# A change to a kernel

A Trainium2 kernel in raw Bass. Each change is traced through the code before it is run; then its result is given, and at the end why.

## The inputs

From the reference program:

~~~python
kernel_name = 'mk_pixart_resid_d1_seqx_r4_a1d9ce'
~~~

The reference program's inputs, by name, type and shape:

~~~text
x: float32 [8, 256, 256]
ctx_1024: float32 [8, 77, 256]
condB_pt: float32 [8]
_lenS2: int32 [8]
L0_xcond_W_a: float32 [256, 256]
L0_xcond_W_c: float32 [256, 512]
L0_ffn_rW1: float32 [128, 256]
L0_ffn_rb1: float32 [128]
L0_ffn_ln_g: float32 [128]
L0_ffn_ln_b: float32 [128]
L0_ffn_rW2: float32 [8, 128]
L0_ffn_rb2: float32 [8]
L0_ffn_qW: float32 [8, 256, 256]
L0_ffn_qb: float32 [8, 256]
L0_ffn_kW: float32 [8, 256, 256]
L0_ffn_kb: float32 [8, 256]
L0_ffn_vW: float32 [8, 256, 256]
L0_ffn_vb: float32 [8, 256]
L0_ffn_oW: float32 [8, 256, 256]
L0_ffn_ob: float32 [8, 256]
~~~

## The kernel

This version passes the check below. Parts that the changes do not touch are left out, as marked.

~~~python
from contextlib import ExitStack
import concourse.bass as bass
from concourse import mybir
ALU = mybir.AluOpType
ACT = mybir.ActivationFunctionType
AX = mybir.AxisListType
F32 = mybir.dt.float32
BF16 = mybir.dt.bfloat16
I32 = mybir.dt.int32
class Step:
    def __init__(self, eng, sem):
        self.eng, self.sem, self.done = eng, sem, 0
    def begin(self, turn, per):
        self.turn, self.per, self.local = turn, per, 0
    def __call__(self, ins, apart=None):
        self.local += 1
        ins.then_inc(self.sem, 1)
        self.eng.wait_ge(self.sem, self.turn * self.per + (self.done + self.local))
        if apart:
            apart(self.eng)
    def end(self, turns):
        assert self.local == self.per, self.local
        self.done += turns * self.per
def pixart_block(nc, x, ctx_e, ctx_t, p_t, src_len, waT, wcT, rw1T, rb1, ln_g, ln_b, rw2T, rb2,
                 qwT, kwT, qkb, vwT, vb, owT, ob, out):
    B, S, E = x.shape
    L = ctx_e.shape[1]
    NE = qwT.shape[0]
    R = rw1T.shape[1]
    H = 16
    D = E // H
    P = 128
    TT = S // P
    KT = E // P
    NT = B * TT
    G = 4
    NG = H // G
    V1 = D + 1
    KR = 6 * D
    KM = KR + 2
    SCALE = float(D) ** -0.5
    WINDOW, DEV_POW, NEG, EPS = 16.0, 128.0, 1e9, 1e-5
    assert TT == 2 and KT == 2 and NG == 4 and E == H * D and NE % 2 == 0 and R == P
    NJ = NE // 2
    HP = P // D
    PARTS = (((0, 1), 0), ((0, 1), 2), ((0,), 4), ((2,), 5)), (((0, 1, 2), 0), ((0, 1), 3), ((0,), 5))
    order = [[m for run, _ in PARTS[n] for m in run] for n in range(2)]
    assert sorted(zip(*order)) == [(0, 0), (0, 1), (0, 2), (1, 0), (1, 1), (2, 0)]
    with ExitStack() as st:
        def sb(name, shape, dt=F32):
            return st.enter_context(nc.sbuf_tensor(name, shape, dt))
        def psum(name):
            return st.enter_context(nc.psum_tensor(name, [P, 512], F32))
        def sem(name):
            return st.enter_context(nc.semaphore(name))
# ... lines 56 to 111 left out
        xs = [sb(f"xs{p}", [P, KT, S]) for p in range(2)]
        wqkv = [sb(f"wqkv{p}", [P, 3, KT, E]) for p in range(2)]
        bqk = sb("bqk", [P, 2 * NE, KT])
        bv = [sb(f"bv{p}", [P, E]) for p in range(2)]
        wo = [sb(f"wo{p}", [P, KT, E]) for p in range(2)]
        x32 = [sb(f"x32{n}", [P, KT, S]) for n in range(2)]
        rest = [sb(f"rest{n}", [P, KT, S]) for n in range(2)]
        parts = [sb(f"parts{n}", [P, 3, KT, S], BF16) for n in range(2)]
        packed = [nc.dram_tensor(f"packed{n}", (3, P, KT * S), BF16).ap() for n in range(2)]
        Qp = [sb(f"Qp{p}", [KM, H, S], BF16) for p in range(2)]
        Kp = [sb(f"Kp{p}", [KM, H, S], BF16) for p in range(2)]
        vaug = [sb(f"vaug{p}", [P, TT, H, V1]) for p in range(2)]
        negm = [sb(f"negm{p}", [P, TT, G]) for p in range(2)]
        mhl = [sb(f"mhl{p}", [P, TT, 2 * G], BF16) for p in range(2)]
        mT = [sb(f"mT{p}", [2 * G, S], BF16) for p in range(2)]
        NP_ = 4
        pexp = [sb(f"pexp{n}", [P, TT, S]) for n in range(NP_)]
        oun = sb("oun", [P, NG, S])
        rcp = sb("rcp", [P, TT, H])
        rgt = sb("rgt", [P, TT, H])
        onm = sb("onm", [P, TT, H, D])
        onT = sb("onT", [P, KT, S])
        NS = 3
        S_BANK, BACK = (0, 1, 2, 1), (4, 2, 4, 2)
        psS = [psum(f"psS{n}") for n in range(NS)]
        psT = [psum(f"psT{n}") for n in range(2)]
        psV = psum("psV")
        psM = [psum("psA"), psum("psB")]
        bank_a, bank_b, bank_c, bank_d = (psS[0], psS[1]), (psS[2], psT[0]), (psT[1], psV), (psM[0], psM[1])
        x_in, const_in, bc_in = sem("x_in"), sem("const_in"), sem("bc_in")
        enc_in = [sem(f"enc_in{q}") for q in range(2)]
        w_in = [sem(f"w_in{p}") for p in range(2)]
        wo_in, mrow_in, stored = sem("wo_in"), sem("mrow_in"), sem("stored")
        xs_in = [sem(f"xs_in{p}") for p in range(2)]
        ident_made, iota_made, pool_step = sem("ident_made"), sem("iota_made"), sem("pool_step")
        dve_step = sem("dve_step")
        masks_made, gauss_arg, gauss_made = sem("masks_made"), sem("gauss_arg"), sem("gauss_made")
        waenc_ps, waenc_made = sem("waenc_ps"), sem("waenc_made")
        var_made, rstd_made = sem("var_made"), sem("rstd_made")
        hn_made, hnT_ps, hnT_made = sem("hn_made"), sem("hnT_ps"), sem("hnT_made")
        score_ps, smax_made, sexp_made = sem("score_ps"), sem("smax_made"), sem("sexp_made")
        al_made, alT_ps, alT_made = sem("al_made"), sem("alT_ps"), sem("alT_made")
        cx_ps, cx_made, co_ps, tanh_made = sem("cx_ps"), sem("cx_made"), sem("co_ps"), sem("tanh_made")
        rh_ps, rh_made, rhT_ps, rhT_made, lg_ps = (sem("rh_ps"), sem("rh_made"), sem("rhT_ps"),
                                                   sem("rhT_made"), sem("lg_ps"))
        lsub_made, lexp_made, gt_made, gT_ps, gT_made, ob_ps, ob_added = (
            sem("lsub_made"), sem("lexp_made"), sem("gt_made"), sem("gT_ps"), sem("gT_made"),
            sem("ob_ps"), sem("ob_added"))
        xT_kept = sem("xT_kept")
        s_ps, max_made, t_ps, exp_made = sem("s_ps"), sem("max_made"), sem("t_ps"), sem("exp_made")
        pv_ps, oun_made = sem("pv_ps"), sem("oun_made")
        misc_ps = [sem("miscA_ps"), sem("miscB_ps")]
        misc_free = [sem("miscA_free"), sem("miscB_free")]
        mhi_made, mhl_made = sem("mhi_made"), sem("mhl_made")
        rcp_made, rgt_made = sem("rcp_made"), sem("rgt_made")
        t1_ps, onm_made, t2_ps, onT_made = sem("t1_ps"), sem("onm_made"), sem("t2_ps"), sem("onT_made")
        hi_made, mid_made, rest_made = sem("hi_made"), sem("mid_made"), sem("rest_made")
        split_made = sem("split_made")
        parts_out, slots_in = sem("parts_out"), sem("slots_in")
        EXTRAS = [[[], [("m", 1, 1)], [("t1", 0, 0)], [("t1", 1, 1)]],
                  [[], [("m", 2, 1), ("t2", 0, 0)], [("o", 0, 1)], []],
                  [[("pq", 0, 0)], [("m", 3, 1)], [], [("pk", 0, 0)]],
                  [[], [("m", 0, 1)], [("v", 0, 0)], []]]
        ROW = [e for quarter in EXTRAS for step in quarter for e in step]
        UNITS = NE * B
        def unit_of(what, g, row):
            return row + {"pq": 2, "pk": 2, "v": 1, "t1": -1, "t2": -1, "o": -1}.get(
                what, 1 if (what, g) == ("m", 0) else 0)
        BEFORE = [("pq", 0, 0), ("pk", 0, 0), ("v", 0, 0), ("pq", 0, 1), ("pk", 0, 1), ("m", 0, 0)]
        bank_of = {(w, g): b for w, g, b in ROW}
        per_row = [sum(b == n for _, _, b in ROW) for n in range(2)]
        ordinal, used = {}, [0, 0]
        for w, g, u in BEFORE + [(w, g, unit_of(w, g, row)) for row in range(UNITS + 1) for w, g, _ in ROW]:
            if 0 <= u < UNITS and (w, g, u) not in ordinal:
                ordinal[(w, g, u)] = used[bank_of[(w, g)]]
                used[bank_of[(w, g)]] += 1
        def use(what, g, u):
            b = bank_of[(what, g)]
            if isinstance(u, int):
                return b, ordinal[(what, g, u)]
            some = 4
            return b, u * per_row[b] + (ordinal[(what, g, some)] - some * per_row[b])
        def bank_written(eng, what, g, u):
            b, n = use(what, g, u)
            eng.wait_ge(misc_ps[b], n + 1)
            return psM[b], misc_free[b]
        def open_bank(pe, what, g, u):
            b, n = use(what, g, u)
            if not (isinstance(n, int) and n == 0):
                pe.wait_ge(misc_free[b], n)
            return psM[b], misc_ps[b]
        def emptied(eng, what, g, u):
            b, n = use(what, g, u)
            eng.wait_ge(misc_free[b], n + 1)
        def rows(eng, quarter):
            quarter(0, 0, 0)
            quarter(0, 1, 0)
            def two_rows(u):
                for n in range(2, 10):
                    if not (isinstance(u, int) and u + n // 4 >= UNITS):
                        quarter(u + n // 4, n % 4, n // 4 % 2)
            with eng.Fori(0, UNITS // 2 - 1) as i:
                two_rows(2 * i)
            two_rows(UNITS - 2)
        def there(u):
            return not isinstance(u, int) or 0 <= u < UNITS
        MIDDLE = [(2, 2), (3, 1)]
        SLOTS_IN = 16 * sum(len(runs) for runs in PARTS)
        S_AHEAD = [(2, 0), (3, 0), (0, 1), (1, 1)]
        block = st.enter_context(nc.Block())
        carried = [0]
        def apart(eng):
            carried[0] += 1
            c = carried[0] % 8
            if eng.engine == nc.vector.engine:
                eng.memset(carry[:, c:c + 1], 0.0)
            else:
                eng.tensor_tensor(carry[:, 8 + c:9 + c], mhalf[:, 0:1], mhalf[:, 0:1], ALU.mult)
        @block.sync
        def _(sp):
            sp.dma_start(acc[:], x.rearrange("b (t p) e -> p (b t) e", p=P)).then_inc(x_in, 16)
            sp.dma_start(pt[:], p_t.partition_broadcast(P)).then_inc(bc_in, 16)
            sp.dma_start(len_i[:], src_len.partition_broadcast(P)).then_inc(bc_in, 16)
            for dst, src in ((encT, ctx_t.rearrange("(k p) n -> p k n", p=P)),
                             (wa, waT.rearrange("(k p) n -> p k n", p=P)),
                             (wc, wcT.rearrange("(k p) n -> p k n", p=P)),
                             (rw1, rw1T.rearrange("(k p) n -> p k n", p=P)),
                             (rw2, rw2T), (obr, ob), (bqk, qkb),
                             (rb1_b, rb1.partition_broadcast(P)), (lng_b, ln_g.partition_broadcast(P)),
                             (lnb_b, ln_b.partition_broadcast(P)), (rb2_b, rb2.partition_broadcast(P))):
                sp.dma_start(dst[:], src).then_inc(const_in, 16)
            for q in range(2):
                sp.dma_start(enc[q][:], ctx_e[q]).then_inc(enc_in[q], 16)
            with sp.Fori(1, B // 2) as i:
                for q in range(2):
                    sp.wait_ge(cx_ps, 2 * i + (q - 1))
                    sp.dma_start(enc[q][:], ctx_e[2 * i + q]).then_inc(enc_in[q], 16)
            def load_qkv(p, jo):
                e = 2 * jo + p
                for n, w in enumerate((qwT, kwT, vwT)):
                    sp.dma_start(wqkv[p][:, n], w[e].rearrange("(k p) o -> p k o", p=P)).then_inc(w_in[p], 16)
                sp.dma_start(bv[p][:], vb[e].partition_broadcast(P)).then_inc(w_in[p], 16)
            def load_o(p, jo):
                sp.dma_start(wo[p][:], owT[2 * jo + p].rearrange("(k p) o -> p k o", p=P)).then_inc(wo_in, 16)
            def load_x(p, b):
                sp.dma_start(xs[p][:], xT[:, b]).then_inc(xs_in[p], 16)
            def send_max(p, g, u):
                emptied(sp, "m", g, u)
                n = 4 * u + g
                if not (isinstance(n, int) and n == 0):
                    sp.wait_ge(mrow_in, 16 * n)
                sp.dma_start(Qp[p][KR:KM, G * g:G * g + G, :], mT[g % 2][:]).then_inc(mrow_in, 16)
            def parts_to_dram(n, low, u):
                if low:
                    sp.wait_ge(split_made, 2 * u + n + 1)
                    sp.dma_start(packed[n][1:3].rearrange("m p f -> p m f"),
                                 parts[n][:, 1:3].rearrange("p m k s -> p m (k s)")).then_inc(parts_out, 16)
                else:
                    sp.wait_ge(hi_made, 2 * u + n + 1)
                    sp.dma_start(packed[n][0], parts[n][:, 0].rearrange("p k s -> p (k s)")).then_inc(parts_out, 16)
            def slots_from_dram(n, p, u):
                for run, at in PARTS[n]:
                    sp.dma_start((Qp, Kp)[n][p][D * at:D * at + D * len(run)].rearrange("p h s -> p (h s)"),
                                 packed[n][run[0]:run[0] + len(run)].rearrange("m (r h) f -> (m r) (h f)", r=D)
                                 ).then_inc(slots_in, 16)
            def before_slots(u):
                sp.wait_ge(parts_out, 64 * u + 64)
                if not (isinstance(u, int) and u < 2):
                    sp.wait_ge(t_ps, H * u - H)
            for p in range(2):
                load_qkv(p, 0)
                load_o(p, 0)
            sp.wait_ge(wo_in, 32)
            sp.wait_ge(xT_kept, B)
            load_x(0, 0)
            load_x(1, 0)
            for u in range(2):
                for n in range(2):
                    parts_to_dram(n, False, u)
                for n in range(2):
                    parts_to_dram(n, True, u)
                if u == 0:
                    before_slots(0)
                    for n in (1, 0):
                        slots_from_dram(n, 0, 0)
                    sp.wait_ge(slots_in, SLOTS_IN)
            send_max(0, 0, 0)
            def row(jo, b, p):
                u = 2 * b + (2 * B * jo + p)
                first, last = (isinstance(b, int) and b == n for n in (0, B - 1))
                if first and p == 1 and jo > 0:
                    sp.wait_ge(wo_in, 32 * (jo + 1))
                one_more = not (last and p == 1 and jo + 1 == NJ)
                two_more = not (last and jo + 1 == NJ)
                if one_more:
                    before_slots(u + 1)
                    slots_from_dram(1, 1 - p, u + 1)
                send_max(p, 1, u)
                if one_more:
                    slots_from_dram(0, 1 - p, u + 1)
                if last and jo + 1 < NJ:
                    load_qkv(p, jo + 1)
                if two_more:
                    load_x(p, 0 if last else b + 1)
                send_max(p, 2, u)
                send_max(p, 3, u)
                if two_more:
                    sp.wait_ge(slots_in, SLOTS_IN * u + 2 * SLOTS_IN)
                    for n in range(2):
                        parts_to_dram(n, False, u + 2)
                if one_more:
                    send_max(1 - p, 0, u + 1)
                if two_more:
                    for n in range(2):
                        parts_to_dram(n, True, u + 2)
                if last and p == 1 and jo + 1 < NJ:
                    emptied(sp, "o", 0, u - 1)
                    load_o(0, jo + 1)
                if first and p == 0 and jo > 0:
                    emptied(sp, "o", 0, u - 1)
                    load_o(1, jo)
            for jo in range(NJ):
                for p in range(2):
                    row(jo, 0, p)
                with sp.Fori(1, B - 1) as b:
                    for p in range(2):
                        row(jo, b, p)
                for p in range(2):
                    row(jo, B - 1, p)
            emptied(sp, "o", 0, UNITS - 1)
            sp.dma_start(out.rearrange("b (t p) e -> p (b t) e", p=P), acc[:]).then_inc(stored, 16)
            sp.wait_ge(stored, 16)
            for p in range(2):
                sp.wait_ge(xs_in[p], 8 * UNITS)
            sp.wait_ge(mrow_in, 16 * NG * UNITS)
            sp.wait_ge(parts_out, 64 * UNITS)
            sp.wait_ge(slots_in, SLOTS_IN * UNITS)
        @block.gpsimd
        def _(pool):
            own = Step(pool, pool_step)
            own.begin(0, 3)
            own(pool.memset(ident[:], 0.0))
            own(pool.affine_select(out=ident[:], in_=ident[:], compare_op=ALU.not_equal, fill=1.0, base=0,
                                   pattern=[[-1, P]], channel_multiplier=1))
            pool.tensor_copy(ident_bf[:], ident[:]).then_inc(ident_made, 1)
            pool.iota(idx[:], pattern=[[1, L]], base=0, channel_multiplier=0,
                      allow_small_or_imprecise_dtypes=True).then_inc(iota_made, 1)
            pool.iota(rank[:], pattern=[[-1, NE]], base=NE, channel_multiplier=0,
                      allow_small_or_imprecise_dtypes=True).then_inc(iota_made, 1)
            for p in range(2):
                pool.memset(vaug[p][:, :, :, D:V1], 1.0)
            own(pool.memset(mhalf[:], -0.5))
            own.end(1)
            with pool.Fori(0, B // 2) as i:
                for n in range(3):
                    for q in range(2):
                        pool.wait_ge(var_made, 6 * i + (2 * n + q + 1))
                        pool.tensor_tensor(rstd[q][:], veps[q][:], mhalf[:], ALU.pow).then_inc(rstd_made, 1)
            def unit(u):
                for n in range(2):
                    pool.wait_ge(hi_made, 2 * u + n + 1)
                    pool.tensor_tensor(rest[n][:], x32[n][:], parts[n][:, 0], ALU.subtract).then_inc(rest_made, 1)
                for n in range(2):
                    pool.wait_ge(mid_made, 2 * u + n + 1)
                    pool.tensor_tensor(parts[n][:, 2], rest[n][:], parts[n][:, 1],
                                       ALU.subtract).then_inc(split_made, 1)
            for u in range(2):
                unit(u)
            with pool.Fori(2, UNITS) as u:
                unit(u)
        @block.tensor
        def _(pe):
            pe.wait_ge(ident_made, 1)
            pe.wait_ge(const_in, 16 * 11)
            half = B * L // 2
            for m in range(KT):
                for c in range(2):
                    for k in range(KT):
                        mm = pe.matmul(psS[0][:, 0:half] if (m, c) == (0, 0) else
                                       [psS[1], psS[2], psT[0]][2 * m + c - 1][:, 0:half],
                                       wa[:, k, m * P:m * P + P], encT[:, k, c * half:c * half + half],
                                       start=(k == 0), stop=(k == KT - 1))
                    mm.then_inc(waenc_ps, 1)
            pe.wait_ge(waenc_made, 4)
            def turn(q):
                for k in range(KT):
                    for t in range(TT):
                        mm = pe.transpose(bank_a[q][:, k * S + t * P:k * S + t * P + P],
                                          hn[q][:, t, k * P:k * P + P], ident[:])
                mm.then_inc(hnT_ps, 1)
            with pe.Fori(0, B // 2) as i:
                for q in range(2):
                    pe.wait_ge(hn_made, 4 * i + (q + 1))
# ... lines 405 to 418 left out
                for q in range(2):
                    pe.wait_ge(alT_made, 2 * i + (q + 1))
                    pe.wait_ge(enc_in[q], 16 * i + 16)
                    for k in range(KT):
                        mm = pe.matmul(bank_c[q][:, k * S:k * S + S], enc[q][:, k * P:k * P + P], alT[q][:],
                                       start=True, stop=True)
                    mm.then_inc(cx_ps, 1)
                for q in range(2):
# ... lines 427 to 448 left out
                for q in range(2):
                    pe.wait_ge(rhT_made, 2 * i + (q + 1))
                    for t in range(TT):
                        mm = pe.matmul(bank_c[q][:, t * NE:t * NE + NE], rhT[q][:, t * P:t * P + P], rw2[:],
                                       start=True, stop=True)
                    mm.then_inc(lg_ps, 1)
            pe.wait_ge(gt_made, 1)
# ... lines 456 to 460 left out
            for b in range(B):
                if b > 1:
                    pe.wait_ge(ob_added, b - 1)
                for t in range(TT):
                    mm = pe.matmul(psM[b % 2][:, t * E:t * E + E], gT[:, TT * b + t, :], obr[:],
                                   start=True, stop=True)
                mm.then_inc(ob_ps, 1)
            pe.wait_ge(ob_added, B)
            def project(what, n, p, u):
                ps, written = open_bank(pe, what, 0, u)
                for m in range(2):
                    for k in range(KT):
                        c = slice(m * P, m * P + P)
                        mm = (pe.matmul(ps[:, m * S:m * S + S], wqkv[p][:, n, k, c], xT[:, u % (2 * B) // 2, k, :],
                                        start=(k == 0), stop=(k == KT - 1)) if n < 2 else
                              pe.matmul(ps[:, m * E:m * E + E], xs[p][:, k, c], wqkv[p][:, n, k, :],
                                        start=(k == 0), stop=(k == KT - 1)))
                mm.then_inc(written, 1)
            def turn_max(g, u):
                pe.wait_ge(mhl_made, 4 * u + g + 1)
                ps, written = open_bank(pe, "m", g, u)
                for t in range(TT):
                    mm = pe.transpose(ps[:].bitcast(BF16)[0:2 * G, t * P:t * P + P], mhl[g % 2][:, t, :], ident_bf[:])
                mm.then_inc(written, 1)
            def scores(p, g, j, u):
                h = G * g + j
                if h == 0:
                    pe.wait_ge(slots_in, SLOTS_IN * u + SLOTS_IN)
                n = H * u + h
                if not (isinstance(n, int) and n < BACK[j]):
                    pe.wait_ge(max_made, n - BACK[j] + 1)
                for t in range(TT):
                    mm = pe.matmul(psS[S_BANK[j]][:, t * S:t * S + S], Qp[p][0:KR, h, t * P:t * P + P],
                                   Kp[p][0:KR, h, :], start=True, stop=True)
                mm.then_inc(s_ps, 1)
            def scores_T(p, h, u):
                n = H * u + h
                if not (isinstance(n, int) and n < 2):
                    pe.wait_ge(exp_made, n - 1)
                for k in range(TT):
                    mm = pe.matmul(psT[h % 2][:, k * S:k * S + S], Kp[p][0:KM, h, k * P:k * P + P],
                                   Qp[p][0:KM, h, :], start=True, stop=True)
                mm.then_inc(t_ps, 1)
            def values(p, h, u):
                g, j = h // G, h % G
                if h == 0:
                    emptied(pe, "v", 0, u)
                if j == 0 and not (isinstance(u, int) and NG * u + g == 0):
                    pe.wait_ge(oun_made, NG * u + g)
                pe.wait_ge(exp_made, H * u + h + 1)
                for k in range(TT):
# ... lines 512 to 516 left out
            def by_token(t, u):
                pe.wait_ge(oun_made, NG * u + NG)
                ps, written = open_bank(pe, "t1", t, u)
                for g in range(NG):
                    mm = pe.transpose(ps[:, g * P:g * P + P], oun[:, g, t * P:t * P + P], ident[:])
                mm.then_inc(written, 1)
            def by_width(u):
                for t in range(TT):
                    emptied(pe, "t1", t, u)
                ps, written = open_bank(pe, "t2", 0, u)
                for k in range(KT):
                    for t in range(TT):
                        mm = pe.transpose(ps[:, k * S + t * P:k * S + t * P + P],
                                          onm[:, t, k * H // KT:(k + 1) * H // KT, :].rearrange("p h d -> p (h d)"),
                                          ident[:])
                mm.then_inc(written, 1)
            def output(p, u):
                emptied(pe, "t2", 0, u)
                ps, written = open_bank(pe, "o", 0, u)
                for t in range(TT):
                    for k in range(KT):
                        mm = pe.matmul(ps[:, t * E:t * E + E], onT[:, k, t * P:t * P + P], wo[p][:, k, :],
                                       start=(k == 0), stop=(k == KT - 1))
                mm.then_inc(written, 1)
            def extra(what, g, p, u):
                if what == "m":
                    turn_max(g, u)
                elif what == "t1":
                    by_token(g, u)
                elif what == "t2":
                    by_width(u)
                elif what == "o":
                    output(p, u)
                else:
                    if what == "pq":
                        pe.wait_ge(w_in[p], 64 * (u // (2 * B)) + 64)
                    elif what == "v":
                        pe.wait_ge(xs_in[p], 8 * (u - p) + 16)
                    project(what, {"pq": 0, "pk": 1, "v": 2}[what], p, u)
            extra("pq", 0, 0, 0)
            extra("pk", 0, 0, 0)
            extra("v", 0, 0, 0)
            extra("pq", 0, 1, 1)
            extra("pk", 0, 1, 1)
            for j in range(G):
                scores(0, 0, j, 0)
            turn_max(0, 0)
            for j in range(G):
                scores(0, 1, j, 0)
            def quarter(u, g, p):
                sg, du = S_AHEAD[g]
                pe.wait_ge(mrow_in, 16 * NG * u + 16 * (g + 1))
                for j in range(G):
                    if there(u + du):
                        scores((p + du) % 2, sg, j, u + du)
                    h = G * g + j
                    scores_T(p, h, u)
                    if j != 2:
                        if h >= 2:
                            values(p, h - 2, u)
                        elif there(u - 1):
                            values(1 - p, H + h - 2, u - 1)
                    for what, eg, _ in EXTRAS[g][j]:
                        v = unit_of(what, eg, u)
                        if there(v):
                            extra(what, eg, (p + unit_of(what, eg, 0)) % 2, v)
                    if j == 2:
                        values(p, h - 2, u)
            rows(pe, quarter)
            values(1, H - 2, UNITS - 1)
            values(1, H - 1, UNITS - 1)
            for what, eg in (("t1", 0), ("t1", 1), ("t2", 0), ("o", 0)):
                extra(what, eg, 1, UNITS - 1)
        @block.scalar
        def _(act):
# ... lines 592 to 599 left out
            def flat(a):
                return a[:].rearrange("p k s -> p (k s)")
            with act.Fori(0, B // 2) as i:
                for q in range(2):
                    act.wait_ge(hnT_ps, 4 * i + (q + 1))
# ... lines 605 to 631 left out
            for n in range(4):
                last = act.activation(gT[:, 4 * n:4 * n + 4, :].rearrange("p a b -> p (a b)"),
                                      [psS[0], psS[1], psS[2], psT[0]][n][0:NE, :], ACT.Copy)
            last.then_inc(gT_made, 1)
            def keep_max(g, u):
                ps, free = bank_written(act, "m", g, u)
                act.activation(mT[g % 2][:], ps[:].bitcast(BF16)[0:2 * G, 0:S], ACT.Copy).then_inc(free, 1)
            def middle(n, u):
                act.wait_ge(rest_made, 2 * u + n + 1)
                act.activation(parts[n][:, 1], rest[n][:], ACT.Copy).then_inc(mid_made, 1)
# ... lines 642 to 645 left out
            def undivided(g, u):
                act.wait_ge(pv_ps, NG * u + g + 1)
                act.activation(oun[:, g, :], psV[:, (g % 2) * S:(g % 2) * S + S], ACT.Copy).then_inc(oun_made, 1)
            def keep_on(u):
                ps, free = bank_written(act, "t2", 0, u)
                act.activation(onT[:].rearrange("p k s -> p (k s)"), ps[:], ACT.Copy).then_inc(free, 1)
            def quarter(u, g, p):
                for j in range(G):
                    h = G * g + j
                    act.wait_ge(t_ps, H * u + h + 1)
                    act.activation(pexp[h % NP_][:].rearrange("p k s -> p (k s)"), psT[h % 2][:],
                                   ACT.Exp, scale=SCALE).then_inc(exp_made, 1)
                    if j == 1:
                        if g > 0:
                            undivided(g - 1, u)
                        elif there(u - 1):
                            undivided(NG - 1, u - 1)
                    if there(u + 2) and (g, j) in MIDDLE:
                        middle(MIDDLE.index((g, j)), u + 2)
                    for what, eg, _ in EXTRAS[g][j]:
                        v = unit_of(what, eg, u)
                        if there(v):
                            if what == "m":
                                keep_max(eg, v)
                            elif what == "t2":
                                keep_on(v)
            rows(act, quarter)
            undivided(NG - 1, UNITS - 1)
            keep_on(UNITS - 1)
        @block.vector
        def _(dve):
# ... lines 677 to 683 left out
            own(dve.tensor_scalar(w_start[:], pt[:], -WINDOW, 0.0, ALU.add, ALU.max))
            own(dve.tensor_scalar(w_end[:], pt[:], WINDOW, None, ALU.add))
            own(dve.tensor_copy(len_f[:], len_i[:]))
            own(dve.tensor_tensor(w_end[:], w_end[:], len_f[:], ALU.min))
            idx_b = idx[:].unsqueeze(1).to_broadcast([P, B, L])
            def per_batch(a):
                return a[:].unsqueeze(2).to_broadcast([P, B, L])
# ... lines 691 to 700 left out
            def stats_of(tiles, q):
                for t in range(TT):
                    last = dve.bn_stats(stats[q][:, t, :], tiles[t])
                own(last, apart)
                for t in range(TT):
                    last = dve.bn_aggr(mv[q][:, t, :], stats[q][:, t, :])
                own(last)
                dve.tensor_scalar(veps[q][:], mv[q][:, :, 1], EPS, None, ALU.add).then_inc(var_made, 1)
            def normalise(dst, tiles, n, i, q):
                dve.wait_ge(rstd_made, 6 * i + (2 * n + q + 1))
                for t in range(TT):
                    last = dve.tensor_scalar(dst[:, t, :], tiles[t], mv[q][:, t, 0:1], rstd[q][:, t:t + 1],
                                             ALU.subtract, ALU.mult)
                return last
            with dve.Fori(0, B // 2) as i:
                own.begin(i, 32)
                tiles = [[acc[:, TT * (2 * i + q) + t, :] for t in range(TT)] for q in range(2)]
# ... lines 718 to 723 left out
                for q in range(2):
# ... lines 725 to 729 left out
                    own(dve.tensor_tensor(sc[q][:], sc[q][:], fb_, ALU.add))
                    dve.tensor_reduce(smx[q][:], sc[q][:], AX.X, ALU.max, negate=True).then_inc(smax_made, 1)
                for q in range(2):
                    dve.wait_ge(sexp_made, 4 * i + (TT * q + TT))
# ... lines 734 to 749 left out
                for q in range(2):
# ... lines 751 to 753 left out
                    own(dve.tensor_tensor(rh[q][:], rh[q][:], lnb_b[:].unsqueeze(1).to_broadcast([P, TT, R]), ALU.add))
                    dve.tensor_scalar(rh[q][:], rh[q][:], 0.0, None, ALU.max).then_inc(rh_made, 1)
                for q in range(2):
                    dve.wait_ge(lg_ps, 2 * i + (q + 1))
# ... lines 758 to 761 left out
            def per_token(a):
                return a[:].unsqueeze(2).to_broadcast([P, NT, NE])
# ... lines 764 to 771 left out
            def pick(src, top, one_hot):
                own(dve.tensor_reduce(top[:], src[:], AX.X, ALU.max))
                own(dve.tensor_tensor(eq[:], src[:], per_token(top), ALU.is_equal))
                own(dve.tensor_tensor(eq[:], eq[:], rank_b, ALU.mult))
                own(dve.tensor_reduce(r3[:], eq[:], AX.X, ALU.max))
                own(dve.tensor_tensor(one_hot[:], eq[:], per_token(r3), ALU.is_equal))
# ... lines 778 to 789 left out
            for q in range(2):
                last = dve.tensor_copy(
                    gates[:].rearrange("p (j b q t) -> p q j b t", j=NJ, b=B, q=2)[:, q],
                    gt[:].rearrange("p (b t) (j q) -> p q j b t", b=B, j=NJ)[:, q])
            own(last)
            own.end(1)
            for b in range(B):
# ... lines 797 to 800 left out
            def keep_32(what, n, u):
                ps, free = bank_written(dve, what, 0, u)
                if not (isinstance(u, int) and u == 0):
                    dve.wait_ge(split_made, 2 * u)
                    dve.wait_ge(parts_out, 64 * u)
                e = 2 * (u // (2 * B)) + u % 2
                dve.tensor_tensor(x32[n][:], ps[:].rearrange("p (k s) -> p k s", k=KT),
                                  bqk[:, bass.ds(NE * n + e, 1), :].rearrange("p o k -> p k o")
                                  .to_broadcast([P, KT, S]), ALU.add).then_inc(free, 1)
                emptied(dve, what, 0, u)
                dve.tensor_copy(parts[n][:, 0], x32[n][:]).then_inc(hi_made, 1)
            def keep_v(p, u):
                ps, free = bank_written(dve, "v", 0, u)
                dve.tensor_tensor(vaug[p][:, :, :, 0:D], ps[:].rearrange("p (t h d) -> p t h d", t=TT, h=H),
                                  bv[p][:].rearrange("p (h d) -> p h d", h=H).unsqueeze(1)
                                  .to_broadcast([P, TT, H, D]), ALU.add).then_inc(free, 1)
            def head_max(g, j, u):
                dve.wait_ge(s_ps, 16 * u + G * g + j + 1)
                dve.tensor_reduce(negm[g % 2][:, :, j], psS[S_BANK[j]][:].rearrange("p (t s) -> p t s", t=TT), AX.X,
                                  ALU.max, negate=True).then_inc(max_made, 1)
            def split_max(g, u):
                dve.wait_ge(max_made, 16 * u + G * g + G)
                dve.tensor_copy(mhl[g % 2][:, :, 0:G], negm[g % 2][:]).then_inc(mhi_made, 1)
                dve.wait_ge(mhi_made, 4 * u + g + 1)
                dve.tensor_tensor(mhl[g % 2][:, :, G:2 * G], negm[g % 2][:], mhl[g % 2][:, :, 0:G],
                                  ALU.subtract).then_inc(mhl_made, 1)
            keep_32("pq", 0, 0)
            keep_32("pk", 1, 0)
            keep_v(0, 0)
            keep_32("pq", 0, 1)
            keep_32("pk", 1, 1)
            for g in range(2):
                for j in range(G):
                    head_max(g, j, 0)
                split_max(g, 0)
            def divide(t, u):
                ps, free = bank_written(dve, "t1", t, u)
                heads = ps[:].rearrange("p (h c) -> p h c", h=H)
                dve.reciprocal(rcp[:, t, :], heads[:, :, D]).then_inc(rcp_made, 1)
                dve.wait_ge(rcp_made, 2 * u + t + 1)
                dve.tensor_scalar(rgt[:, t, :], rcp[:, t, :], gates[:, bass.ds(TT * u + t, 1)], None,
                                  ALU.mult).then_inc(rgt_made, 1)
                dve.wait_ge(rgt_made, 2 * u + t + 1)
                dve.tensor_tensor(onm[:, t], heads[:, :, 0:D],
                                  rgt[:, t, :].unsqueeze(2).to_broadcast([P, H, D]), ALU.mult).then_inc(free, 1)
            def accumulate(b, u):
                ps, free = bank_written(dve, "o", 0, u)
                a = acc[:, bass.ds(TT * b, TT), :]
                dve.tensor_tensor(a, a, ps[:].rearrange("p (t e) -> p t e", t=TT), ALU.add).then_inc(free, 1)
            def quarter(u, g, p):
                sg, du = S_AHEAD[g]
                for j in range(G):
                    if there(u + du):
                        head_max(sg, j, u + du)
                    if j == G - 1 and there(u + du):
                        split_max(sg, u + du)
                    for what, eg, _ in EXTRAS[g][j]:
                        v = unit_of(what, eg, u)
                        if there(v):
                            vp = (p + unit_of(what, eg, 0)) % 2
                            if what == "t1":
                                divide(eg, v)
                            elif what == "o":
                                accumulate((v - vp) % (2 * B) // 2, v)
                            elif what == "v":
                                keep_v(vp, v)
                            elif what == "pq":
                                keep_32("pq", 0, v)
                            elif what == "pk":
                                keep_32("pk", 1, v)
            rows(dve, quarter)
            divide(0, UNITS - 1)
            divide(1, UNITS - 1)
            accumulate(B - 1, UNITS - 1)
def kernel(**inputs):
    import numpy as np
    import concourse.bacc as bacc
    from concourse.bass_utils import run_bass_kernel_spmd
    def turned(a):
        return np.ascontiguousarray(np.swapaxes(a, -1, -2))
    def by_row(w):
        n, e_out, e_in = w.shape
        return np.ascontiguousarray(w.reshape(n, hp, kt, d, e_in).transpose(0, 4, 2, 3, 1).reshape(n, e_in, e_out))
    heads, kt = 16, 2
    i = {k: np.asarray(v) for k, v in inputs.items()}
    f = {n: i["L0_ffn_" + n] for n in ("rW1", "rb1", "ln_g", "ln_b", "rW2", "rb2", "qW", "qb", "kW", "kb",
                                       "vW", "vb", "oW", "ob")}
    ctx = i["ctx_1024"]
    d = f["qW"].shape[1] // heads
    hp = heads // kt
    arrays = {
# ... lines 892 to 896 left out
        "rw2T": turned(f["rW2"]), "rb2": f["rb2"],
        "qwT": by_row(f["qW"]), "kwT": by_row(f["kW"]),
        "qkb": np.ascontiguousarray(np.stack([f["qb"], f["kb"]]).reshape(-1, hp, kt, d)
                                    .transpose(3, 1, 0, 2).reshape(128, -1, kt)),
        "vwT": turned(f["vW"]), "vb": f["vb"], "owT": turned(f["oW"]), "ob": f["ob"],
    }
    nc = bacc.Bacc("TRN2", target_bir_lowering=False, num_devices=1)
    args = {n: nc.dram_tensor("in_" + n, a.shape, mybir.dt.from_np(a.dtype), kind="ExternalInput").ap()
            for n, a in arrays.items()}
    out = nc.dram_tensor("out_0", i["x"].shape, F32, kind="ExternalOutput").ap()
# ... lines 907 to 910 left out
~~~

## The check

Each version is built for the chip and then run in the instruction-level simulator with its race detector on. The run must end, and the outputs must be finite and agree with the reference within bounds. A version can fail by a data race, a semaphore race, a deadlock, NaN or inf, wrong values, a read of memory that it has not written, or a refusal by the build. The simulator fills memory that was never written with NaN and refuses most reads of bytes that still belong to an earlier tile. The race detector takes semaphore waits and drains, with what follows from them, as order. Queue order serves between TensorE's matmuls and transposes, except in the row-tile case below; on another engine it does not order a compute instruction's write after an earlier compute instruction's read, whatever the distance. It also counts as data races, when nothing orders them, two engines on one PSUM bank and 32-partition quadrant, reads included; two matmuls from different row tiles of one tiling mode into one bank and quadrant; and two Pool instructions in which different Q7 cores both read or both write the same 16 partitions, the cores being counted from each operand's start partition. A wait on an engine's compute instruction covers its earlier compute instructions. Most reads of SBUF or PSUM bytes last written under another tensor's name are refused, padding included.

## Change 1, to the kernel above

~~~diff
--- before.py
+++ after.py
@@ -140,7 +140,7 @@
         bank_a, bank_b, bank_c, bank_d = (psS[0], psS[1]), (psS[2], psT[0]), (psT[1], psV), (psM[0], psM[1])
         x_in, const_in, bc_in = sem("x_in"), sem("const_in"), sem("bc_in")
         enc_in = [sem(f"enc_in{q}") for q in range(2)]
-        w_in = [sem(f"w_in{p}") for p in range(2)]
+        wqk_in, wv_in = [sem(f"wqk_in{p}") for p in range(2)], [sem(f"wv_in{p}") for p in range(2)]
         wo_in, mrow_in, stored = sem("wo_in"), sem("mrow_in"), sem("stored")
         xs_in = [sem(f"xs_in{p}") for p in range(2)]
         ident_made, iota_made, pool_step = sem("ident_made"), sem("iota_made"), sem("pool_step")
@@ -168,10 +168,10 @@
         hi_made, mid_made, rest_made = sem("hi_made"), sem("mid_made"), sem("rest_made")
         split_made = sem("split_made")
         parts_out, slots_in = sem("parts_out"), sem("slots_in")
-        EXTRAS = [[[], [("m", 1, 1)], [("t1", 0, 0)], [("t1", 1, 1)]],
-                  [[], [("m", 2, 1), ("t2", 0, 0)], [("o", 0, 1)], []],
-                  [[("pq", 0, 0)], [("m", 3, 1)], [], [("pk", 0, 0)]],
-                  [[], [("m", 0, 1)], [("v", 0, 0)], []]]
+        EXTRAS = [[[], [("m", 1, 1)], [("pq", 0, 0)], [("t1", 0, 1)]],
+                  [[("t1", 1, 0)], [("m", 2, 1)], [("pk", 0, 0)], [("t2", 0, 1)]],
+                  [[], [("m", 3, 0)], [("o", 0, 1)], []],
+                  [[], [("m", 0, 0)], [("v", 0, 1)], []]]
         ROW = [e for quarter in EXTRAS for step in quarter for e in step]
         UNITS = NE * B
         def unit_of(what, g, row):
@@ -204,18 +204,18 @@
             b, n = use(what, g, u)
             eng.wait_ge(misc_free[b], n + 1)
         def rows(eng, quarter):
-            quarter(0, 0, 0)
-            quarter(0, 1, 0)
-            def two_rows(u):
-                for n in range(2, 10):
-                    if not (isinstance(u, int) and u + n // 4 >= UNITS):
-                        quarter(u + n // 4, n % 4, n // 4 % 2)
-            with eng.Fori(0, UNITS // 2 - 1) as i:
-                two_rows(2 * i)
-            two_rows(UNITS - 2)
+            def row(u, p):
+                for g in range(NG):
+                    quarter(u, g, p)
+            row(0, 0)
+            with eng.Fori(0, UNITS // 2 - 2) as i:
+                row(2 * i + 1, 1)
+                row(2 * i + 2, 0)
+            for u in range(UNITS - 3, UNITS):
+                row(u, u % 2)
         def there(u):
             return not isinstance(u, int) or 0 <= u < UNITS
-        MIDDLE = [(2, 2), (3, 1)]
+        MIDDLE = [(1, 0), (2, 1)]
         SLOTS_IN = 16 * sum(len(runs) for runs in PARTS)
         S_AHEAD = [(2, 0), (3, 0), (0, 1), (1, 1)]
         block = st.enter_context(nc.Block())
@@ -246,11 +246,13 @@
                 for q in range(2):
                     sp.wait_ge(cx_ps, 2 * i + (q - 1))
                     sp.dma_start(enc[q][:], ctx_e[2 * i + q]).then_inc(enc_in[q], 16)
-            def load_qkv(p, jo):
+            def load_qk(p, jo):
+                for n, w in enumerate((qwT, kwT)):
+                    sp.dma_start(wqkv[p][:, n], w[2 * jo + p].rearrange("(k p) o -> p k o", p=P)).then_inc(wqk_in[p], 16)
+            def load_v(p, jo):
                 e = 2 * jo + p
-                for n, w in enumerate((qwT, kwT, vwT)):
-                    sp.dma_start(wqkv[p][:, n], w[e].rearrange("(k p) o -> p k o", p=P)).then_inc(w_in[p], 16)
-                sp.dma_start(bv[p][:], vb[e].partition_broadcast(P)).then_inc(w_in[p], 16)
+                sp.dma_start(wqkv[p][:, 2], vwT[e].rearrange("(k p) o -> p k o", p=P)).then_inc(wv_in[p], 16)
+                sp.dma_start(bv[p][:], vb[e].partition_broadcast(P)).then_inc(wv_in[p], 16)
             def load_o(p, jo):
                 sp.dma_start(wo[p][:], owT[2 * jo + p].rearrange("(k p) o -> p k o", p=P)).then_inc(wo_in, 16)
             def load_x(p, b):
@@ -269,8 +271,8 @@
                 else:
                     sp.wait_ge(hi_made, 2 * u + n + 1)
                     sp.dma_start(packed[n][0], parts[n][:, 0].rearrange("p k s -> p (k s)")).then_inc(parts_out, 16)
-            def slots_from_dram(n, p, u):
-                for run, at in PARTS[n]:
+            def slots_from_dram(n, p, runs):
+                for run, at in PARTS[n][runs]:
                     sp.dma_start((Qp, Kp)[n][p][D * at:D * at + D * len(run)].rearrange("p h s -> p (h s)"),
                                  packed[n][run[0]:run[0] + len(run)].rearrange("m (r h) f -> (m r) (h f)", r=D)
                                  ).then_inc(slots_in, 16)
@@ -279,7 +281,8 @@
                 if not (isinstance(u, int) and u < 2):
                     sp.wait_ge(t_ps, H * u - H)
             for p in range(2):
-                load_qkv(p, 0)
+                load_qk(p, 0)
+                load_v(p, 0)
                 load_o(p, 0)
             sp.wait_ge(wo_in, 32)
             sp.wait_ge(xT_kept, B)
@@ -293,7 +296,7 @@
                 if u == 0:
                     before_slots(0)
                     for n in (1, 0):
-                        slots_from_dram(n, 0, 0)
+                        slots_from_dram(n, 0, slice(None))
                     sp.wait_ge(slots_in, SLOTS_IN)
             send_max(0, 0, 0)
             def row(jo, b, p):
@@ -305,25 +308,28 @@
                 two_more = not (last and jo + 1 == NJ)
                 if one_more:
                     before_slots(u + 1)
-                    slots_from_dram(1, 1 - p, u + 1)
+                    slots_from_dram(1, 1 - p, slice(0, 1))
                 send_max(p, 1, u)
                 if one_more:
-                    slots_from_dram(0, 1 - p, u + 1)
-                if last and jo + 1 < NJ:
-                    load_qkv(p, jo + 1)
+                    slots_from_dram(1, 1 - p, slice(1, None))
+                    slots_from_dram(0, 1 - p, slice(None))
+                send_max(p, 2, u)
                 if two_more:
                     load_x(p, 0 if last else b + 1)
-                send_max(p, 2, u)
+                if last and jo + 1 < NJ:
+                    load_v(p, jo + 1)
+                if jo + 1 < NJ and (isinstance(b, int) and (b, p) in ((B - 2, 1), (B - 1, 0))):
+                    load_qk(1 - p, jo + 1)
+                if two_more:
+                    sp.wait_ge(slots_in, SLOTS_IN * u + 2 * SLOTS_IN)
+                    parts_to_dram(0, False, u + 2)
+                    parts_to_dram(0, True, u + 2)
+                    parts_to_dram(1, False, u + 2)
                 send_max(p, 3, u)
                 if two_more:
-                    sp.wait_ge(slots_in, SLOTS_IN * u + 2 * SLOTS_IN)
-                    for n in range(2):
-                        parts_to_dram(n, False, u + 2)
+                    parts_to_dram(1, True, u + 2)
                 if one_more:
                     send_max(1 - p, 0, u + 1)
-                if two_more:
-                    for n in range(2):
-                        parts_to_dram(n, True, u + 2)
                 if last and p == 1 and jo + 1 < NJ:
                     emptied(sp, "o", 0, u - 1)
                     load_o(0, jo + 1)
@@ -333,11 +339,12 @@
             for jo in range(NJ):
                 for p in range(2):
                     row(jo, 0, p)
-                with sp.Fori(1, B - 1) as b:
+                with sp.Fori(1, B - 2) as b:
                     for p in range(2):
                         row(jo, b, p)
-                for p in range(2):
-                    row(jo, B - 1, p)
+                for b in (B - 2, B - 1):
+                    for p in range(2):
+                        row(jo, b, p)
             emptied(sp, "o", 0, UNITS - 1)
             sp.dma_start(out.rearrange("b (t p) e -> p (b t) e", p=P), acc[:]).then_inc(stored, 16)
             sp.wait_ge(stored, 16)
@@ -371,7 +378,6 @@
                 for n in range(2):
                     pool.wait_ge(hi_made, 2 * u + n + 1)
                     pool.tensor_tensor(rest[n][:], x32[n][:], parts[n][:, 0], ALU.subtract).then_inc(rest_made, 1)
-                for n in range(2):
                     pool.wait_ge(mid_made, 2 * u + n + 1)
                     pool.tensor_tensor(parts[n][:, 2], rest[n][:], parts[n][:, 1],
                                        ALU.subtract).then_inc(split_made, 1)
@@ -549,8 +555,9 @@
                     output(p, u)
                 else:
                     if what == "pq":
-                        pe.wait_ge(w_in[p], 64 * (u // (2 * B)) + 64)
+                        pe.wait_ge(wqk_in[p], 32 * (u // (2 * B)) + 32)
                     elif what == "v":
+                        pe.wait_ge(wv_in[p], 32 * (u // (2 * B)) + 32)
                         pe.wait_ge(xs_in[p], 8 * (u - p) + 16)
                     project(what, {"pq": 0, "pk": 1, "v": 2}[what], p, u)
             extra("pq", 0, 0, 0)
~~~

### Trace

1. Diff hunks in order.
- `w_in` becomes `wqk_in` and `wv_in`, two semaphores each.
- `EXTRAS` moves steps and banks: pq at (0,2), pk at (1,2), t1 at (0,3) bank 1 and (1,0) bank 0, t2 at (1,3) bank 1, m3 and m0 in bank 0, o at (2,2), v at (3,2) bank 1.
- `rows` runs row 0 with an int, a loop over pairs, then three int rows.
- `MIDDLE` becomes (1,0), (2,1).
- `load_qkv` is split; `slots_from_dram` takes a slice of runs.
- The SP row is reordered; its loop ends at B-2, with two int values of b after it.
- The Pool unit finishes n=0 before n=1.
- The tensor engine waits on the new semaphores.

2. Bank ordinals. Bank 0 has pq, t1_1, pk, m3, m0, so 5 per row. Bank 1 has m1, t1_0, m2, t2, o, v, so 6. BEFORE gives bank 0: pq0=0, pk0=1, pq1=2, pk1=3, m0(0)=4; bank 1: v0=0. Row 0: m1=1, pq2=5, m2=2, pk2=6, m3=7, m0(1)=8, v1=3. Row 1: m1=4, pq3=9, t1_0(0)=5, t1_1(0)=10, m2=6, pk3=11, t2(0)=7, m3=12, o(0)=8, m0(2)=13, v2=9. Does the symbolic form agree from row 1? pq(4)=14 gives 14-5=9 for pq3. t1_0(4)=29 gives 5 for unit 0. v(4)=21 gives 3 for v1, which `emptied(pe, "v", 0, u)` needs in row 1. m0(4)=23 gives 8. All agree. pq2 would be wrong symbolically (4 against 5), but row 0 is an int row.

3. End of the loop. `Fori(0, UNITS // 2 - 2)` ends with row UNITS-4, whose pq is unit UNITS-2, so nothing symbolic goes out of range. Rows UNITS-3 to UNITS-1 are ints and take exact ordinals; in UNITS-2 and UNITS-1 pq and pk vanish. The SP loop ends at b=B-3, at most unit UNITS-5. The tail t1_0, t1_1, t2, o matches the ROW order. Closed.

4. Does each bank opening find its emptier earlier? Bank 0: pq waits for m0(u) (ACT, row u-1 at (3,1)); t1_1 for pq (DVE at (0,2)); pk for t1_1 (DVE (1,0)); m3 for pk (DVE (1,2)); m0 for m3 (ACT (2,1)). Bank 1: m1 for v(u); t1_0 for m1 (ACT (0,1)); m2 for t1_0 (DVE (0,3)); t2 for m2; o for t2 (ACT (1,3)); v for o (DVE (2,2)). Each is at an earlier or equal step in the emptier's program, so no cycle comes from the banks. `open_bank` waits for all n earlier frees, so increments from two engines on one `misc_free` stay ordered.

5. Is `oun` overwritten under t1? `undivided(0, u)` runs on ACT at (1,1) after `pv_ps` 4u+1, from values(3), issued by the tensor engine at (1,1). `by_token(1, u-1)` is at (1,0), before it. The Trainium skill states that matmuls complete in program order, so that wait covers the transposes. `by_token(0, u-1)` at (0,3) waits `oun_made` 4u, met by ACT at (0,1). The margin is one step, and it holds.

6. Other t1, t2 and o buffers. `onm` is rewritten only after `misc_ps` for t1_0, behind the previous by_width in the same queue. `onT` is rewritten after the t2 bank, behind the previous output. by_width at (1,3) waits for both t1 frees, the second from DVE at (1,0). `acc`: o(u) opens bank 1 only after o(u-1) was freed, so the vector engine's read and write are ordered.

7. Split chain for unit u+2. DVE at (0,2) runs keep_32 pq: `split_made` 2(u+2), `parts_out` 64(u+2). Unit u+1's last store is in SP row u-1 after send_max(3), fed by ACT middle(1, u+1) at (2,1) of row u-1: before row u, so no cycle. Row 0 needs 4 and 128: the 4 comes from Pool's unit(0) and unit(1), and the SP prologue, which waits for it, issues the stores that make the 128 before `send_max(0, 0, 0)`. Pool does hi0, rest0, mid0, split0, hi1, rest1, mid1, split1. ACT middle(0) at (1,0) needs rest0, from DVE (0,2). ACT middle(1) at (2,1) needs rest1, from hi1 at DVE (1,2) after split0. The orders agree. ACT's prologue lines are left out (642 to 645); they are unchanged, and their order is not seen.

8. Could the interleaved Pool order lose a dependence? The split reads `rest[n]` after `mid_made`, which follows `rest_made`. The next write of `rest[n]` follows `hi_made`, whose keep_32 waited `split_made` 2u. `parts[0]` is not rewritten until `parts_out` 64(u+1). pk's wait for `parts_out` 64u may see n=0 stores of its own unit in flight, but pq on the same engine already waited for that value, when all of them were older. Closed.

9. SP row. before_slots(u+1) waits `parts_out` 64(u+2) and `t_ps` 16u, so unit u-1's reads of slot 1-p are done. `PARTS[1]` as 1+2 runs plus 4 of `PARTS[0]` is 7, equal to SLOTS_IN/16. Each is issued before send_max(2), which scores at (2,0) needs. Next, `slots_in` covers unit u+1 before `packed` is overwritten. Before send_max(3,u), SP needs hi0, split0 and hi1: DVE (0,2), ACT (1,0), DVE (1,2). The tensor engine needs m3's row only at (3,0). split1 is waited for after send_max(3), while ACT (2,1) needs nothing later from SP. No deadlock.

10. `mT` reuse. keep_max(2) overwrites mT[0] after the tensor engine passed `mrow_in` for m0 at (0,0); m3 follows m1's wait at (1,0); m0(u+1) follows m2's at (2,0); m1(u+1) follows m3's at (3,0). `mhl` and `negm`: turns at (0,1), (1,1), (2,1), (3,1) precede the scores whose `s_ps` the rewriting head_max awaits.

11. Weight loads. The 16 token blocks copied from four banks make B=8. `load_qk(0, jo+1)` is issued in row (B-2,1) after send_max(2); the last readers, pq and pk of unit (B-1,0), ran in row (B-2,0). `load_qk(1, jo+1)` is in row (B-1,0); readers were in row (B-2,1) at (0,2) and (1,2). Is the load too late for the first use? pq of the next jo, p=0, is in row (B-1,0), one row after issue; p=1 is in row (B-1,1), likewise. Two DMAs make 32, matching `32 * (u // (2 * B)) + 32`.

12. `load_v(p, jo+1)` overwrites `wqkv[p][:, 2]` and `bv[p]` after m2(u) is emptied. v(u) was in row u-1, and bank 1 cannot hold m2 before keep_v's free, so both readers are done. The next v(p=0) is in row (B-1,1), after the load in (B-1,0). keep_v's read of `bv` follows `misc_ps`, behind the `wv_in` wait. The q/k and v slices are disjoint.

13. `load_x` after send_max(2,u) is also behind v(u). `vaug` of u+1 is written at (3,2), after values(15, u-1) at (0,1). `wo`: o of the first jo unit is at (2,2) of row (0,1), behind SP's `wo_in` wait through `mrow_in`; reloads wait for the last o to be emptied.

14. Forecast: no fault found. The riskiest new access is the `oun` rewrite behind by_token(1), closed by `act.wait_ge(pv_ps, NG * u + g + 1)`; next is the early q/k weight load, closed by send_max(2)'s `emptied(sp, "m", g, u)`. A pass is expected.

Verdict before the run: it passes the check (chance of passing: 88 in 100).

### Result

The version passed the check.

## Why change 1 passed

A near version read memory that it had not written, or went out of bounds:

~~~text
RuntimeError: Attempt to read data for sbuf tensor onT (id: 113) accessed memory that's uninitialized
~~~

From that version to this one:

~~~diff
--- before.py
+++ after.py
@@ -205,14 +205,13 @@
             eng.wait_ge(misc_free[b], n + 1)
         def rows(eng, quarter):
-            quarter(0, 0, 0)
-            quarter(0, 1, 0)
-            def two_rows(u):
-                for n in range(2, 10):
-                    if not (isinstance(u, int) and u + n // 4 >= UNITS):
-                        quarter(u + n // 4, n % 4, n // 4 % 2)
+            def row(u, p):
+                for g in range(NG):
+                    quarter(u, g, p)
+            row(0, 0)
             with eng.Fori(0, UNITS // 2 - 2) as i:
-                two_rows(2 * i)
-            for u in (UNITS - 4, UNITS - 2):
-                two_rows(u)
+                row(2 * i + 1, 1)
+                row(2 * i + 2, 0)
+            for u in range(UNITS - 3, UNITS):
+                row(u, u % 2)
         def there(u):
             return not isinstance(u, int) or 0 <= u < UNITS
~~~

The place most likely to break is the start of `rows`. The new `EXTRAS` puts `("o", 0, 1)` at step (2,2), for unit u-1, so in row 0 it names unit -1. Only `return not isinstance(u, int) or 0 <= u < UNITS` drops it, and it does so only for a Python int. `row(0, 0)` keeps all four quarters of row 0 int, so both t2 and o of unit -1 vanish.

Of row 0, the near version built only `quarter(0, 0, 0)` and `quarter(0, 1, 0)` with ints. Step (1,3), with t2, was skipped there. `two_rows(2 * i)` then began at quarter 2 with a loop value, `there` answered true, and the first trip ran `output` for unit -1. Its `emptied(pe, "t2", 0, u)` asks `misc_free[1]` for 6·(-1)+7+1 = 2, which v0 and m1 of unit 0 supply. The matmul then reads `onT` before any `keep_on`, which is the tensor named in the message.

In the kernel before the change, the last of these was o at (1,2), inside the two int quarters. The deciding rule is in the code: a unit below 0 is filtered only when it is an int.

On a chip. No chip run of this version is shown, and a pass in the simulator leaves that open.

The trace in hindsight. The forecast was right. Recounted: o(u) = 6u+8, t2(u) = 6u+7, pq(u) = 5u-6, 7 runs per unit, last looped row UNITS-4. Step 2 came nearest, with "row 0 is an int row", but used it only for the ordinal of pq2. Step 3 tested the end of the loop for units out of range, not the start, where unit -1 would enter through o at (2,2); that guard was never named as a risk. Step 14 ranked the `oun` rewrite first instead. Step 7 left ACT's unprinted prologue order open; the pass settles that it works in the simulator. The pass also settles the doubts about bank order and the early q/k load there.

To carry over. When work for an earlier unit moves to a later step of a software-pipelined row, check that every step naming unit -1 lies in rows peeled with Python ints, because a guard such as `there` lets any loop value through.
